# A change to a kernel

A Trainium2 kernel in raw Bass. Each change is traced through the code before it is run; then its result is given, and at the end why.

## The inputs

From the reference program:

~~~python
kernel_name = 'mk_prb_d1_jaxref_r8_73d949'
_drawn_inputs = setup_inputs
def setup_inputs(seed: int=0):
    np.random.seed(seed)
    _w = jnp.asarray
    def _L0_attn_setup():
        import jax, jax.numpy as jnp
        import numpy as np
        from math import sqrt
        ROPE_BASE = 6000.0
        def _rope_tables(seq_len, rope_dim, dtype):
            inv_freq = 1.0 / ROPE_BASE ** (jnp.arange(0, rope_dim, 2, dtype=jnp.float32) / rope_dim)
            t = jnp.arange(seq_len, dtype=jnp.float32)
            freqs = jnp.outer(t, inv_freq)
            emb = jnp.concatenate([freqs, freqs], axis=-1)
            return (jnp.cos(emb).astype(dtype), jnp.sin(emb).astype(dtype))
        def _rotate_half(x):
            x1, x2 = jnp.split(x, 2, axis=-1)
            return jnp.concatenate([-x2, x1], axis=-1)
        key = jax.random.key(seed)
        k1, k2, k3 = jax.random.split(key, 3)
        B, S, D = (2, 256, 128)
        H, DK = (16, 64)
        x = jax.random.normal(k1, (B, S, D), dtype=jnp.float32)
        W_qkv = jax.random.normal(k2, (3, H, DK, D), dtype=jnp.float32) * 0.02
        W_o = jax.random.normal(k3, (D, H * DK), dtype=jnp.float32) * 0.02
        return {'x': x, 'W_qkv': W_qkv, 'W_o': W_o}
    _L0_attn_in = _L0_attn_setup()
    def _L0_ffn_setup():
        import jax, jax.numpy as jnp
        import numpy as np
        TOP_K = 2
        key = jax.random.key(seed)
        ks = jax.random.split(key, 5)
        B, T, D, F, E = (2, 256, 128, 512, 8)
        x = jax.random.normal(ks[0], (B, T, D), dtype=jnp.float32)
        router_w = jax.random.normal(ks[1], (D, E + 1), dtype=jnp.float32) * 0.02
        router_b = jax.random.normal(ks[2], (E + 1,), dtype=jnp.float32) * 0.02
        w1 = jax.random.normal(ks[3], (E, D, F), dtype=jnp.float32) * 0.02
        w2 = jax.random.normal(ks[4], (E, F, D), dtype=jnp.float32) * 0.02
        return {'x': x, 'router_w': router_w, 'router_b': router_b, 'w1': w1, 'w2': w2}
    _L0_ffn_in = _L0_ffn_setup()
    _d = {'L0_attn_x': _L0_attn_in['x'], 'L0_attn_W_qkv': _L0_attn_in['W_qkv'], 'L0_attn_W_o': _L0_attn_in['W_o'], 'L0_ffn_router_w': _L0_ffn_in['router_w'], 'L0_ffn_router_b': _L0_ffn_in['router_b'], 'L0_ffn_w1': _L0_ffn_in['w1'], 'L0_ffn_w2': _L0_ffn_in['w2']}
    _x0 = _d['L0_attn_x']
    _d['L0_attn_x'] = jax.random.normal(jax.random.fold_in(jax.random.key(seed), 1), (32, 256, 128), dtype=_x0.dtype)
    del _x0
    return _d
def setup_inputs(seed=0):
    import zlib
    import numpy as np
    out = dict(_drawn_inputs(seed))
    spreads = {}
    factors = {'L0_ffn_router_b': 4.64,
     'L0_ffn_w1': 5.693,
     'L0_ffn_w2': 5.602,
     'L0_attn_W_qkv': 2.808,
     'L0_attn_W_o': 2.831}
    for name, (base, spread) in spreads.items():
        noise = np.random.default_rng([zlib.crc32(name.encode()), seed]).standard_normal(out[name].shape)
        drawn = base * np.exp(spread * noise) if base else spread * noise
        out[name] = jnp.asarray(drawn.astype(out[name].dtype))
    for name, factor in factors.items():
        out[name] = (out[name] * factor).astype(out[name].dtype)
    return out
~~~

## The kernel

This version passes the check below. Parts that the changes do not touch are left out, as marked.

~~~python
from contextlib import ExitStack
import concourse.bass as bass
from concourse import mybir
F32 = mybir.dt.float32
F16 = mybir.dt.float16
I16 = mybir.dt.int16
I32 = mybir.dt.int32
ALU = mybir.AluOpType
ACT = mybir.ActivationFunctionType
AX = mybir.AxisListType
P = 128
B, SEQ, D = 32, 256, 128
H, DK = 16, 64
ROPE = DK // 2
E, F = 8, 512
NT = B * SEQ // P
TPS = SEQ // P
GRP = 4
NG = H // GRP
FB = F // P
TOP = 2
MID = B // 2
PER = NT // MID
EARLY = 4
ET = 2 * P
MAX_T = NT * P // ET
TILES = TOP * NT * P // ET + E
SPARE = P
ROWS = SPARE + TILES * ET
BODY = 4
BITS = E.bit_length() - 1
ROW = D + 1
SENDS = 2
OUTPUTS = 3
LC = 16
NL = NT // LC
LQ = LC // 4
W_SCALE = 64.0
UNSCALE = 1.0 / W_SCALE
EPS = 1e-5
MASKED = 3.0e38
PW = P + 2 * P
PROLOGUE = [("rest", 0), ("rest", 1), ("rope", 0), ("rope", 1), ("rest", 2), ("rest", 3), ("rope", 2), ("rope", 3),
            ("v_low", 0), ("v_low", 1)]
PAIRS = H // 2
OPENERS = ((0, "rope", 0), (0, "rest", 0), (1, "rope", 1), (1, "rest", 1), (2, "v_high", 0), (2, "rest", 2),
           (3, "rope", 2), (3, "v_high", 1), (4, "rope", 3), (4, "rest", 3))
USUAL = ((0, "rope", 1), (0, "rest", 2), (1, "rope", 2), (1, "rest", 3), (2, "rope", 3), (2, "v_high", 0),
         (3, "v_high", 1), (4, "y", 0), (5, "y", 1))
AHEAD = ((3, "rest", 0), (6, "rope", 0), (7, "rest", 1))
AHEAD_OPENING = ((5, "rest", 0), (6, "rope", 0), (7, "rest", 1))
VALUES = ((6, "v_low", 0), (7, "v_low", 1))
PJ_BANKS = 2
ROPES = 4
STACKED = 16
LO_HI = ((1, 0), (0, 1), (0, 0))
T_LAG, PV_LAG, OUT_LAG, INV_LAG, SPLIT_LAG = 1, 2, 2, 3, 4
BACK = ((0, 0), (1, 0), (0, 1), (1, 1))
DVE_TURNED = (2, 4, 6, 8)
QUAD = 4
SUMS = 2 * QUAD
OPENING, FORMER, TURN, REOPEN, LATTER, FINAL = range(6)
FILLS = (OPENING, REOPEN)
def plan(b):
    nearer, further = b + 1 < B, b + 2 < B and b != MID - 1
    opening = b in (0, MID)
    steps = [(p, kind, j, b + 2) for p, kind, j in (AHEAD_OPENING if opening else AHEAD) if further]
    steps += [(p, kind, j, b if kind == "v_high" else b - 1 if kind == "y" else b + 1)
              for p, kind, j in (OPENERS if opening else USUAL) if nearer or kind in ("v_high", "y")]
    steps += [(p, kind, j, b + 1) for p, kind, j in VALUES if nearer]
    return sorted(steps, key=lambda step: step[0])
UNITS = [(None, None, kind, j, 0) for kind, j in PROLOGUE]
for _b in range(B):
    UNITS += [(_b, s, kind, j, of) for s, kind, j, of in plan(_b)]
    if _b in (MID - 1, B - 1):
        UNITS += [(_b, PAIRS, "y", t, _b) for t in range(TPS)]
def attention_and_experts(nc, x, wqk, wvo, rw, rb, experts, tables, sorted_x, sorted_y, out):
    with ExitStack() as ctx:
        def sb(name, shape, dt):
            return ctx.enter_context(nc.sbuf_tensor(name, shape, dt))
        def sem(name):
            return ctx.enter_context(nc.semaphore(name))
        acc = sb("acc", [P, NT, D], F32)
        xnT_hi = sb("xnT_hi", [P, NT * P], F16)
        xnT_lo = sb("xnT_lo", [P, NT * P], F16)
# ... lines 86 to 106 left out
        arena = sb("arena", [P, 26 * 1024 + 512], F32)
        def view(at, words, dt=F32):
            v = arena[:, at:at + words]
            return v if dt == F32 else v.bitcast(dt)
        STACK0, V, ROT, W, STACK1, PART, OT0, OT1, TURNED, ROPED, MASKS = (
            n * 1024 for n in (0, 4, 6, 7, 11, 15, 19, 21, 23, 24, 25))
# ... lines 113 to 141 left out
        probsT = sb("probsT", [P, 4, PW], F32)
        neg_max = sb("neg_max", [P, 4, TPS], F32)
        total = sb("total", [P, SUMS, TPS], F32)
        inv_total = sb("inv_total", [P, SUMS, TPS], F32)
        inv_parts = sb("inv_parts", [P, 2, SUMS, TPS], F16)
        ident_h = sb("ident_h", [P, P], F16)
        o_whole = sb("o_whole", [P, OUTPUTS, SEQ], F32)
        rot_q, rot_k = (view(ROT + i * 512, 2 * SEQ).rearrange("p (f t) -> p f t", f=2) for i in range(2))
        causal = sb("causal", [P, PW], F32)
        raw_e = [view((OT0 if e < EARLY else PART) + e % EARLY * 2 * F, 2 * F) for e in range(E)]
        w_all = view(W, E * 2 * F, F16).rearrange("p (e l k f) -> p e l k f", e=E, l=2, k=2)
        w_hi, w_lo = w_all[:, :, 0, :, :], w_all[:, :, 1, :, :]
        hid = [view(OT1 + i * 512, 512) for i in range(4)]
        hid_hi = [view(TURNED + i * 512, 512, F16).rearrange("p (f t) -> p f t", f=FB) for i in range(2)]
        hid_lo = [view(ROPED + i * 512, 512, F16).rearrange("p (f t) -> p f t", f=FB) for i in range(2)]
        xs = [view(OT0 + i * 2 * ROW, 2 * ROW).rearrange("p (k d) -> p k d", d=ROW) for i in range(BODY)]
        xs_hi = [view(OT0 + 8 * ROW + i * 128, 128, F16) for i in range(2)]
        xs_lo = [view(OT0 + 8 * ROW + 256 + i * 128, 128, F16) for i in range(2)]
        ys = [view(PART + i * 256, 256).rearrange("p (k d) -> p k d", d=D) for i in range(2)]
        bank = [ctx.enter_context(nc.psum_tensor(f"bank{i}", [P, 512], F32)) for i in range(8)]
        PJ, SC, TP = bank[0:2], bank[2:4], bank[4:6]
        PV = [b[:, 0:SEQ] for b in bank[6:8]]
        INV = [b[:, SEQ:2 * SEQ] for b in bank[6:8]]
        LG = bank[6:8]
        XB, HB, YB = bank[0:2], bank[2:6], bank[6:8]
        x_in = [sem(f"x_in{i}") for i in range(NL)]
        wqk_in, wvo_in, const_in = sem("wqk_in"), sem("wvo_in"), sem("const_in")
        raw_in = [sem(f"raw_in{e}") for e in range(E)]
        raw_hi, split = sem("raw_hi"), sem("split")
        zeroed, made = sem("zeroed"), sem("made")
        dv = sem("dv")
        mean_done, squared, var_done, rstd_done, xn_done = (sem(n) for n in ("mean_done", "squared", "var_done", "rstd_done", "xn_done"))
        xT_ready, xT_hi, xT_done, logits_ready, exp_logits = (sem(n) for n in ("xT_ready", "xT_hi", "xT_done", "logits_ready", "exp_logits"))
        logits_done, mixed = sem("logits_done"), sem("mixed")
        cleared, held_ready, behind_ready, routed = (sem(n) for n in ("cleared", "held_ready", "behind_ready", "routed"))
        normalised, send_ready, sent = sem("normalised"), sem("send_ready"), sem("sent")
        pj_ready = sem("pj_ready")
        rest_hi, rest_lo = sem("rest_hi"), sem("rest_lo")
        turn_done, rope_sum, rope_hi = (sem(n) for n in ("turn_done", "rope_sum", "rope_hi"))
        q_rope_lo, k_rope_lo = sem("q_rope_lo"), sem("k_rope_lo")
        v_ready = sem("v_ready")
        q_stacked = [sem(f"q_stacked{r}") for r in range(GRP)]
        k_stacked = [sem(f"k_stacked{r}") for r in range(GRP)]
        s_ready, s_masked, exp_done, inv_done, t_ready, pv_done = (sem(n) for n in (
            "s_ready", "s_masked", "exp_done", "inv_done", "t_ready", "pv_done"))
        inv_hi, inv_ready, inv_turned = (sem(n) for n in ("inv_hi", "inv_ready", "inv_turned"))
        t_out = [sem("t_out_dve"), sem("t_out_act")]
        o_out, o_scaled, o_hi, o_done = sem("o_out"), sem("o_scaled"), sem("o_hi"), sem("o_done")
        y_done = sem("y_done")
        early_scaled, early_low = sem("early_scaled"), sem("early_low")
        xs_in = [sem(f"xs_in{i}") for i in range(BODY)]
        xs_ready, xs_high, xs_done = (sem(n) for n in ("xs_ready", "xs_high", "xs_done"))
        h_ready, h_gelu, h_hi, h_hi_act, h_lo, y2_ready, y2_done = (sem(n) for n in (
            "h_ready", "h_gelu", "h_hi", "h_hi_act", "h_lo", "y2_ready", "y2_done"))
        ys_out = [sem(f"ys_out{i}") for i in range(2)]
        gated = sem("gated")
        gathered = [sem(f"gathered{i}") for i in range(len(BACK))]
        stored = sem("stored")
        block = ctx.enter_context(nc.Block())
        MADE = 7
        ZEROED = 3 + E + 1 + 3
        sent_rows = nc.dram_tensor("sent_rows_dram", (ROWS, ROW), F32, kind="Internal").ap()
        x_tiles = x.rearrange("b (t p) d -> p (b t) d", p=P)
        out_tiles = out.rearrange("b (t p) d -> p (b t) d", p=P)
        def head_rows(unit, c):
            g = 8 * (unit // 2) + 4 * (c // 2) + 2 * (unit % 2)
            dims = slice(c % 2 * 16, c % 2 * 16 + 16)
            return raw_qk[:, g:g + 2, :].rearrange("p g (r n) -> p r g n", r=GRP)[:, :, :, dims]
        WQK = [(4 * unit + c, head_rows(unit, c)) for unit in range(4) for c in range(4)]
        def by_head(w):
            return w.rearrange("p (r g n) -> p r g n", r=GRP, g=2)
        def evicted(b, s):
            before = sum(1 for turned in DVE_TURNED if turned <= s)
            return (t_out[0], 4 * b + before) if s in DVE_TURNED else (t_out[1], 12 * b + s + 1 - before)
        def past(b, p, lag):
            return (b, p - lag) if p >= lag else None if b in (0, MID) else (b - 1, p - lag + PAIRS)
        def former_samples(body):
            body(0, 0, OPENING)
            for b in range(1, MID - 1):
                body(b, b % 2, FORMER)
            body(MID - 1, 1, TURN)
        def latter_samples(body):
            body(MID, 0, REOPEN)
            for b in range(MID + 1, B - 1):
                body(b, b % 2, LATTER)
            body(B - 1, 1, FINAL)
        def units_at(b, p):
            return [(kind, j, of, u, PJ[u % PJ_BANKS]) for u, (at, period, kind, j, of) in enumerate(UNITS) if (at, period) == (b, p)]
        def due(b, p, lag):
            then = past(b, p, lag)
            return units_at(*then) if then else []
        def parts(kind, j):
            of, first_c = q_part if j < 2 else k_part, 0 if kind == "rope" else 2
            return [of[:, first_c:first_c + 2, l, j % 2, :] for l in range(2)]
        def both(psum):
            return psum[:].rearrange("p (c t) -> p c t", c=2)
        def read_out(kind, j, of):
            return {"rest": (rest_lo, 4 * of + j + 1), "rope": (turn_done, ROPES * of + j + 1), "v_low": (v_ready, 4 * of + j + 1),
                    "v_high": (v_ready, 4 * of + j + 3), "y": (y_done, 2 * of + j + 1)}[kind]
        def bank_free(u):
            _, _, kind, j, of = UNITS[u - PJ_BANKS]
            return read_out(kind, j, of)
        @block.sync
        def _(sp):
            for i in range(NL):
                sp.dma_start(acc[:, i * LC:(i + 1) * LC, :], x_tiles[:, i * LC:(i + 1) * LC, :]).then_inc(x_in[i], 16)
                if i == 1:
                    sp.dma_start(raw_qk.rearrange("p g n -> p (g n)"), wqk[:, 0:16 * P]).then_inc(wqk_in, 16)
            sp.dma_start(raw_vo, wvo).then_inc(wvo_in, 16)
            pair = sent_rows.rearrange("(k p) d -> p k d", p=P)
            sp.wait_ge(zeroed, ZEROED)
            for i in range(4):
                n = ROWS // P // 4
                at, k = i * n, n if i < 3 else ROWS // P - 3 * n
                sp.dma_start(pair[:, at:at + k, :], zero_rows.unsqueeze(1).broadcast_to([P, k, ROW])).then_inc(cleared, 16)
            sp.dma_start(sorted_y[0:SPARE, :], zero_rows[:, 0:D]).then_inc(cleared, 16)
            def load_expert(e):
                sp.dma_start(raw_e[e], experts[:, e * 2 * F:(e + 1) * 2 * F]).then_inc(raw_in[e], 16)
            def stack(of, to, done, r):
                sp.dma_start(to[:, r, :, :, :].rearrange("p l u n -> p (l u n)"),
                             of[32 * r:32 * r + 32, :, :, :, :].rearrange("p c l u n -> p c (l u n)")).then_inc(done[r], 16)
            def stack_q(n, parity):
                sp.wait_ge(rest_lo, 4 * n + 2)
                sp.wait_ge(q_rope_lo, 2 * n + 2)
                for r in range(GRP):
                    stack(q_part, q_stack[parity], q_stacked, r)
            def stack_k(n, parity):
                sp.wait_ge(rest_lo, 4 * n + 4)
                sp.wait_ge(k_rope_lo, 2 * n + 2)
                for r in range(GRP):
                    stack(k_part, k_stack[parity], k_stacked, r)
            sp.wait_ge(split, 3)
            for e in range(EARLY):
                load_expert(e)
            stack_q(0, 0)
            stack_k(0, 0)
            def sample(b, parity, at):
                if at == OPENING:
                    sp.wait_ge(routed, 1)
                    sp.wait_ge(cleared, 16 * 5)
                if at != FINAL:
                    stack_q(b + 1, 1 - parity)
                    stack_k(b + 1, 1 - parity)
                if at == TURN:
                    for r in range(GRP):
                        sp.wait_ge(q_stacked[r], STACKED * (b + 2))
                        sp.wait_ge(k_stacked[r], STACKED * (b + 2))
                    for e in range(EARLY, E):
                        load_expert(e)
# ... lines 291 to 294 left out
            def store_former(b):
                u = b - MID
                for t in range(TPS):
                    sp.wait_ge(gathered[2 + t], 32 * u + 16)
                tiles_at = slice(TPS * u, TPS * u + TPS) if isinstance(u, int) else bass.ds(TPS * u, TPS)
                sp.dma_start(out_tiles[:, tiles_at, :], acc[:, tiles_at, :]).then_inc(stored, 16)
            def store_own(b):
                sp.wait_ge(y_done, TPS * b + TPS)
                tiles_at = slice(TPS * b, TPS * b + TPS) if isinstance(b, int) else bass.ds(TPS * b, TPS)
                sp.dma_start(out_tiles[:, tiles_at, :], acc[:, tiles_at, :]).then_inc(stored, 16)
            former_samples(sample)
            def load(i, k):
                at = SPARE + i * ET
                sp.dma_start(xs[k], sent_rows[at:at + ET, :].rearrange("(k p) d -> p k d", p=P) if isinstance(i, int) else
                             sent_rows[bass.ds(at, ET), :].rearrange("(k p) d -> p k d", p=P)).then_inc(xs_in[k], 16)
            sp.wait_ge(sent, 16 * TOP * NT)
            sp.wait_ge(y_done, TPS * (MID - 1))
            for i in range(BODY):
                load(i, i)
            def body(n, last):
                for k in range(BODY):
                    i = BODY * n + k
                    sp.wait_ge(gated, i + 1)
                    at = SPARE + i * ET
                    rows = sorted_y[at:at + ET, :] if isinstance(i, int) else sorted_y[bass.ds(at, ET), :]
                    sp.dma_start(rows.rearrange("(k p) d -> p k d", p=P), ys[k % 2]).then_inc(ys_out[k % 2], 16)
                    if not last:
                        load(i + BODY, k)
            with sp.Fori(0, TILES // BODY - 1) as n:
                body(n, False)
            body(TILES // BODY - 1, True)
            latter_samples(sample)
            store_own(B - 1)
            sp.wait_ge(stored, 16 * 2 * (B - MID))
        @block.gpsimd
        def _(pool):
            pool.dma_start(rw_f[:], rw).then_inc(const_in, 16)
            pool.dma_start(rb_all[:], rb.rearrange("(a e) -> a e", a=1).broadcast_to([P, E + 1])).then_inc(const_in, 16)
            half_rope = ROPE // 2
            for rot, n in ((rot_q, 0), (rot_k, 1)):
                for f, row in ((0, 0), (1, half_rope)):
                    pool.dma_start(rot[:, f, :], tables[n, row:row + half_rope, f * SEQ:(f + 1) * SEQ].unsqueeze(0)
                                   .broadcast_to([P // half_rope, half_rope, SEQ])).then_inc(const_in, 16)
            nc.gpsimd.memset(ident[:], 0.0).then_inc(zeroed, 1)
            nc.gpsimd.memset(causal[:], 0.0).then_inc(zeroed, 1)
            nc.gpsimd.memset(half[:], -0.5).then_inc(zeroed, 1)
            for e in range(E + 1):
                nc.gpsimd.memset(rank[:, e:e + 1], float(E + 1 - e)).then_inc(zeroed, 1)
            nc.gpsimd.memset(below, 1.0).then_inc(zeroed, 1)
            nc.gpsimd.memset(ones, 1.0).then_inc(zeroed, 1)
            nc.gpsimd.memset(zero_rows, 0.0).then_inc(zeroed, 1)
            pool.wait_ge(zeroed, ZEROED)
            nc.gpsimd.affine_select(out=ident[:], in_=ident[:], compare_op=ALU.not_equal, fill=1.0, base=0,
                                    pattern=[[-1, P]], channel_multiplier=1).then_inc(made, 1)
# ... lines 349 to 351 left out
            nc.gpsimd.affine_select(out=below, in_=below, compare_op=ALU.is_gt, fill=0.0, base=0,
                                    pattern=[[1, P]], channel_multiplier=-1).then_inc(made, 1)
            nc.gpsimd.iota(lane_i[:], pattern=[[0, 1]], base=0, channel_multiplier=1).then_inc(made, 1)
            nc.gpsimd.iota(grid_i, pattern=[[1, TILES]], base=0, channel_multiplier=0).then_inc(made, 1)
            pool.wait_ge(made, MADE - 1)
            nc.gpsimd.tensor_copy(ident_h[:], ident[:]).then_inc(made, 1)
            for i in range(NL):
                ts = slice(i * LC, (i + 1) * LC)
                pool.wait_ge(var_done, i + 1)
                nc.gpsimd.tensor_tensor(rstd[:, ts], small[:, 0, ts], half[:, ts], ALU.pow).then_inc(rstd_done, 1)
            def rope_add(j, m):
                if j >= 2:
                    pool.wait_ge(q_rope_lo, 2 * m + j - 1)
                elif not (isinstance(m, int) and m == 0):
                    pool.wait_ge(k_rope_lo, 2 * m + j - 1)
                pool.wait_ge(turn_done, ROPES * m + j + 1)
                r = roped[j % 2]
                nc.gpsimd.tensor_tensor(r[:, 0, :], by_cos[:, 0, :], by_sin[:, 1, :], ALU.subtract)
                nc.gpsimd.tensor_tensor(r[:, 1, :], by_cos[:, 1, :], by_sin[:, 0, :], ALU.add).then_inc(rope_sum, 1)
            for j in range(ROPES):
                rope_add(j, 0)
            for e in range(EARLY):
                pool.wait_ge(raw_hi, 4 + e)
                nc.gpsimd.tensor_scalar(raw_e[e], raw_e[e], W_SCALE, 1.0, ALU.mult, ALU.mult).then_inc(early_scaled, 1)
            for e in range(EARLY):
                pool.wait_ge(early_scaled, e + 1)
                nc.gpsimd.tensor_tensor(w_lo[:, e, :, :], raw_e[e].rearrange("p (k f) -> p k f", k=2), w_hi[:, e, :, :],
                                        ALU.subtract).then_inc(early_low, 1)
            def o_split(J, j, parity):
                whole = o_whole[:, J % OUTPUTS, :]
                pool.wait_ge(o_scaled, J + 1)
                hi, lo = ot_hi[parity][:, j, :], ot_lo[parity][:, j, :]
                nc.gpsimd.tensor_copy(hi, whole).then_inc(o_hi, 1)
                pool.wait_ge(o_hi, J + 1)
                nc.gpsimd.tensor_tensor(lo, whole, hi, ALU.subtract).then_inc(o_done, 1)
            def q_rope_low(j, m):
                pool.wait_ge(rope_hi, ROPES * m + j + 1)
                hi, lo = parts("rope", j)
                nc.gpsimd.tensor_tensor(lo, roped[j % 2], hi, ALU.subtract).then_inc(q_rope_lo, 1)
            def normalise_row(b, i):
                tile = PER * b + i
                if tile >= SENDS:
                    pool.wait_ge(sent, 16 * TOP * (tile - SENDS + 1))
                nc.gpsimd.tensor_scalar(stage[:, i % SENDS, 0:D], acc[:, tile, :], neg_mean[:, tile:tile + 1], rstd[:, tile:tile + 1],
                                        ALU.add, ALU.mult).then_inc(normalised, 1)
                nc.gpsimd.tensor_copy(stage[:, i % SENDS, D:ROW], gates[:, tile, 0:1]).then_inc(send_ready, 1)
            def send(b, k):
                i, n = k // TOP, k % TOP
                tile = PER * b + i
                pool.wait_ge(sent, 16 * (TOP * tile + n))
                if n > 0:
                    nc.gpsimd.tensor_copy(stage[:, i % SENDS, D:ROW], gates[:, tile, n:n + 1]).then_inc(send_ready, 1)
                pool.wait_ge(send_ready, TOP * tile + n + 1)
                pool.wait_ge(normalised, tile + 1)
                nc.gpsimd.indirect_dma_start(
                    out=sent_rows, out_offset=bass.IndirectOffsetOnAxis(ap=slots[:, tile, n:n + 1], axis=0),
                    in_=stage[:, i % SENDS, :], in_offset=None).then_inc(sent, 16)
            def gate(i, k):
                pool.wait_ge(y2_done, i + 1)
                for j in range(ET // P):
                    last = nc.gpsimd.tensor_scalar(ys[k % 2][:, j, :], ys[k % 2][:, j, :], xs[k][:, j, D:ROW], 1.0, ALU.mult, ALU.mult)
                last.then_inc(gated, 1)
            def gather(b, k):
                u = b - MID
                t, n = BACK[k % 4]
                tile = (TPS * u if k < 4 else TPS * b) + t
                if n > 0:
                    pool.wait_ge(gathered[t], 32 * u + 16 * (k // 4) + 16)
                elif k >= 4:
                    pool.wait_ge(mixed, b + 1)
                nc.gpsimd.indirect_dma_start(
                    out=acc[:, tile, :], out_offset=None, in_=sorted_y[0:ROWS, :], compute_op=ALU.add,
                    in_offset=bass.IndirectOffsetOnAxis(ap=slots[:, tile, n:n + 1], axis=0)).then_inc(gathered[k % 4], 16)
            pool.wait_ge(routed, 1)
            pool.wait_ge(cleared, 16 * 5)
            def sample(b, parity, at):
                for p in range(PAIRS):
                    then = past(b, p, SPLIT_LAG)
                    if then:
                        o_split(8 * then[0] + then[1], then[1], then[0] % 2)
                    for kind, j, of, u, psum in due(b, p, 2):
                        if kind == "rope" and j < 2:
                            q_rope_low(j, of)
                    if b < MID:
                        if p % TOP == 0:
                            normalise_row(b, p // TOP)
                        send(b, p)
                    else:
                        gather(b, p)
                    for kind, j, of, u, psum in units_at(b, p):
                        if kind == "rope":
                            rope_add(j, of)
            def rest_of(b):
                for p in range(PAIRS - SPLIT_LAG, PAIRS):
                    o_split(8 * b + p, p, b % 2)
            former_samples(sample)
            rest_of(MID - 1)
            for i in range(TILES):
                gate(i, i % BODY)
            for done in ys_out:
                pool.wait_ge(done, 16 * TILES // 2)
            latter_samples(sample)
            rest_of(B - 1)
        @block.scalar
        def _(act):
            def raw(dst, src):
                nc.scalar.activation(dst, src, ACT.Copy, scale=W_SCALE).then_inc(raw_hi, 1)
            def square(i):
                act.wait_ge(mean_done, i + 1)
                for t in range(LC):
                    at = i * LC + t
                    last = nc.scalar.activation(xn[i % 2][:, t, :], acc[:, at, :], ACT.Square, bias=neg_mean[:, at:at + 1],
                                                accum_out=small[:, 2, at:at + 1])
                last.then_inc(squared, 1)
            def xT_high(i):
                for q in range(LQ):
                    n = i * LQ + q
                    act.wait_ge(xT_ready, n + 1)
                    nc.scalar.activation(xnT_hi[:, n * 512:(n + 1) * 512], bank[n % 4][:], ACT.Copy).then_inc(xT_hi, 1)
# ... lines 471 to 485 left out
            def rest_high(j, u, psum, m, staged_before):
                if staged_before:
                    if j % 2 == 0:
                        for done in (q_stacked if j < 2 else k_stacked):
                            act.wait_ge(done, STACKED * m)
                act.wait_ge(pj_ready, u + 1)
                nc.scalar.activation(parts("rest", j)[0], both(psum), ACT.Copy,
                                     scale=-UNSCALE / 8 if j < 2 else UNSCALE).then_inc(rest_hi, 1)
            def rope_high(j, m):
                act.wait_ge(rope_sum, ROPES * m + j + 1)
                nc.scalar.activation(parts("rope", j)[0], roped[j % 2], ACT.Copy).then_inc(rope_hi, 1)
            def v_copy(kind, t, u, psum, done):
                if done is not None:
                    act.wait_ge(pv_done, done)
                act.wait_ge(pj_ready, u + 1)
                at = 0 if kind == "v_low" else 512
                nc.scalar.activation(v_sb[:, t, at:at + 512], psum[:], ACT.Copy, scale=UNSCALE).then_inc(v_ready, 1)
# ... lines 503 to 511 left out
            def split_high(e):
                act.wait_ge(raw_in[e], 16)
                nc.scalar.activation(w_hi[:, e, :, :], raw_e[e].rearrange("p (k f) -> p k f", k=2),
                                     ACT.Copy, scale=W_SCALE).then_inc(raw_hi, 1)
            for e in range(EARLY):
                split_high(e)
            def t_evict(G, s):
                act.wait_ge(t_ready, G + 1)
                if not (isinstance(G, int) and G < 4):
                    act.wait_ge(pv_done, G - 3)
                nc.scalar.activation(probsT[:, s % 4, :], TP[s % 2][:, 0:PW], ACT.Copy).then_inc(t_out[1], 1)
            def o_copy(J, j):
                act.wait_ge(inv_turned, J + 1)
                if J >= OUTPUTS:
                    act.wait_ge(o_done, J - OUTPUTS + 1)
                nc.scalar.activation(o_whole[:, J % OUTPUTS, :], PV[j % 2], ACT.Copy).then_inc(o_out, 1)
            def exps(b, s, at_first):
                G = 16 * b + s
                act.wait_ge(s_masked, G + 1)
                if not (at_first and s < 4):
                    act.wait_ge(t_ready, G - 3)
                if not (at_first and s < SUMS) and s % QUAD == 0:
                    act.wait_ge(inv_done, G // QUAD - 1)
                for t, (at, w) in enumerate(((0, P), (P, 2 * P))):
                    last = nc.scalar.activation(probs[:, s % 4, at:at + w], masked[:, s % 4, at:at + w], ACT.Exp,
                                                bias=neg_max[:, s % 4, t:t + 1], scale=-1.0,
                                                accum_out=total[:, s % SUMS, t:t + 1])
                last.then_inc(exp_done, 1)
            def sample(b, parity, at):
                if at == OPENING:
                    act.wait_ge(early_low, EARLY)
                for p in range(PAIRS):
# ... lines 544 to 549 left out
                    if at == REOPEN and p == 0:
                        for done in ys_out:
                            act.wait_ge(done, 16 * TILES // 2)
                    for kind, j, of, u, psum in units_at(b, p):
                        if kind == "rest":
# ... lines 555 to 560 left out
            def turned(then):
                if then:
                    for s in (2 * then[1], 2 * then[1] + 1):
                        if s not in DVE_TURNED:
                            t_evict(16 * then[0] + s, s % 4)
            def rest_of(b):
                turned((b, 6))
                o_copy(8 * b + 5, 5)
                turned((b, 7))
                o_copy(8 * b + 6, 6)
                o_copy(8 * b + 7, 7)
# ... lines 572 to 576 left out
            def xs_part(i, k):
                act.wait_ge(xs_ready, i + 1)
                if not (isinstance(i, int) and i < 2):
                    act.wait_ge(h_ready, 2 * i - 2)
                nc.scalar.activation(xs_hi[k % 2], XB[k % 2][:, 0:ET], ACT.Copy).then_inc(xs_high, 1)
            def output(i, k, first):
                act.wait_ge(y2_ready, i + 1)
                if not first:
                    act.wait_ge(ys_out[k % 2], 16 * (i // 2) if isinstance(i, int) else 8 * (i - k % 2))
                nc.scalar.activation(ys[k % 2].rearrange("p k d -> p (k d)"), YB[k % 2][:, 0:ET], ACT.Copy).then_inc(y2_done, 1)
            def body(n, first, last):
                for k in range(BODY):
                    i = BODY * n + k
                    if not (last and k == BODY - 1):
                        xs_part(i + 1, k + 1)
                    for j in range(2):
                        act.wait_ge(h_ready, 2 * i + j + 1)
                        if not (first and k < 2):
                            act.wait_ge(h_lo, 2 * i + j - 3)
                        nc.scalar.activation(hid[k % 2 * 2 + j], HB[k % 2 * 2 + j][:], ACT.Gelu, scale=UNSCALE).then_inc(h_gelu, 1)
                    act.wait_ge(h_gelu, 2 * i + 2)
                    if not (first and k < 2):
                        act.wait_ge(y2_ready, i - 1)
                    nc.scalar.activation(hid_hi[k % 2][:, 2:4, :].rearrange("p f t -> p (f t)"), hid[k % 2 * 2 + 1],
                                         ACT.Copy).then_inc(h_hi_act, 1)
                    if not (first and k == 0):
                        output(i - 1, (k - 1) % BODY, first and k <= 2)
# ... lines 604 to 612 left out
        def _(dve):
            steps = [0]
            def step(ins):
                steps[0] += 1
                ins.then_inc(dv, 1)
                dve.wait_ge(dv, steps[0])
            def low(dst, src, hi, n):
                dve.wait_ge(raw_hi, n)
                return nc.vector.scalar_tensor_tensor(dst, src, W_SCALE, hi, ALU.mult, ALU.subtract)
            def xT_low(i):
                for q in range(LQ):
                    n = i * LQ + q
                    dve.wait_ge(xT_hi, n + 1)
                    nc.vector.tensor_tensor(xnT_lo[:, n * 512:(n + 1) * 512], bank[n % 4][:],
                                            xnT_hi[:, n * 512:(n + 1) * 512], ALU.subtract).then_inc(xT_done, 1)
            def means(i):
                ts = slice(i * LC, (i + 1) * LC)
                dve.wait_ge(x_in[i], 16)
                step(nc.vector.reduce_sum(small[:, 1, ts], acc[:, ts, :], axis=AX.X))
                nc.vector.tensor_scalar(neg_mean[:, ts], small[:, 1, ts], -1.0 / D, None, ALU.mult).then_inc(mean_done, 1)
            def normalise(i):
                ts = slice(i * LC, (i + 1) * LC)
                dve.wait_ge(squared, i + 1)
                nc.vector.tensor_scalar(small[:, 0, ts], small[:, 2, ts], 1.0 / D, EPS, ALU.mult, ALU.add).then_inc(var_done, 1)
                if i >= 1:
                    xT_low(i - 1)
                dve.wait_ge(rstd_done, i + 1)
                for t in range(LC):
                    at = i * LC + t
                    last = nc.vector.tensor_scalar(xn[i % 2][:, t, :], acc[:, at, :], neg_mean[:, at:at + 1], rstd[:, at:at + 1],
                                                   ALU.add, ALU.mult)
                last.then_inc(xn_done, 1)
# ... lines 645 to 659 left out
            def per_expert(v):
                return v.unsqueeze(2).broadcast_to([P, NT, E + 1])
# ... lines 662 to 735 left out
            def router_mix():
                step(nc.vector.tensor_tensor(small[:, 0, :], skip, rstd[:], ALU.mult))
                step(nc.vector.tensor_tensor(small[:, 1, :], small[:, 0, :], neg_mean[:], ALU.mult))
                step(nc.vector.tensor_scalar(small[:, 2, :], small[:, 0, :], 1.0, None, ALU.add))
                nc.vector.tensor_copy(small[:, 3, :], small[:, 2, :]).then_inc(routed, 1)
            def row(v, tile):
                return v[:, tile, :] if isinstance(tile, int) else v[:, bass.ds(tile, 1), :].rearrange("p a d -> p (a d)")
            def mix(b):
                if b < MID:
                    dve.wait_ge(normalised, TPS * b + TPS)
                for t in range(TPS):
                    tile = b * TPS + t
                    a = row(acc, tile)
                    last = nc.vector.tensor_scalar(a, a, row(small[:, 2, :].unsqueeze(2), tile),
                                                   row(small[:, 1, :].unsqueeze(2), tile), ALU.mult, ALU.add)
                last.then_inc(mixed, 1)
            def turn(j, u, psum, m):
                rot = rot_q if j < 2 else rot_k
                cos, sin = (rot[:, f, :].unsqueeze(1).broadcast_to([P, 2, SEQ]) for f in range(2))
                dve.wait_ge(pj_ready, u + 1)
                if not (isinstance(m, int) and m == 0 and j == 0):
                    dve.wait_ge(rope_sum, ROPES * m + j)
                nc.vector.tensor_tensor(by_cos, both(psum), cos, ALU.mult)
                nc.vector.tensor_tensor(by_sin, both(psum), sin, ALU.mult).then_inc(turn_done, 1)
            def rest_low(j, psum, m):
                dve.wait_ge(rest_hi, 4 * m + j + 1)
                hi, lo = parts("rest", j)
                nc.vector.scalar_tensor_tensor(lo, both(psum), -UNSCALE / 8 if j < 2 else UNSCALE, hi,
                                               ALU.mult, ALU.subtract).then_inc(rest_lo, 1)
            def rope_low(j, m):
                dve.wait_ge(rope_hi, ROPES * m + j + 1)
                hi, lo = parts("rope", j)
                nc.vector.tensor_tensor(lo, roped[j % 2], hi, ALU.subtract).then_inc(q_rope_lo if j < 2 else k_rope_lo, 1)
# ... lines 769 to 784 left out
            def masks(b, s):
                dve.wait_ge(s_ready, 8 * b + s // 2 + 1)
                if not (b == 0 and s < 4):
                    dve.wait_ge(exp_done, 16 * b + s - 2)
                for i in range(2):
                    for t, (at, w) in enumerate(((0, P), (P, 2 * P))):
                        last = nc.vector.tensor_tensor_reduce(
                            out=masked[:, (s + i) % 4, at:at + w], in0=SC[i][:, at:at + w], in1=causal[:, at:at + w],
                            scale=1.0, scalar=MASKED, op0=ALU.add, op1=ALU.min, accum_out=neg_max[:, (s + i) % 4, t:t + 1])
                    last.then_inc(s_masked, 1)
            def invert(N, n):
                dve.wait_ge(exp_done, QUAD * N + QUAD)
                of = slice(n % 2 * QUAD, n % 2 * QUAD + QUAD)
                inv, hi, lo = inv_total[:, of, :], inv_parts[:, 0, of, :], inv_parts[:, 1, of, :]
                nc.vector.reciprocal(inv, total[:, of, :]).then_inc(inv_done, 1)
                if N >= 2:
                    dve.wait_ge(inv_turned, 2 * N - 2)
                dve.wait_ge(inv_done, N + 1)
                nc.vector.tensor_scalar(hi, inv, W_SCALE, None, ALU.mult).then_inc(inv_hi, 1)
                dve.wait_ge(inv_hi, N + 1)
                nc.vector.scalar_tensor_tensor(lo, inv, W_SCALE, hi, ALU.mult, ALU.subtract).then_inc(inv_ready, 1)
            def t_evict(G, s):
                dve.wait_ge(t_ready, G + 1)
                if not (isinstance(G, int) and G < 4):
                    dve.wait_ge(pv_done, G - 3)
                nc.vector.tensor_copy(probsT[:, s % 4, :], TP[s % 2][:, 0:PW]).then_inc(t_out[0], 1)
            def o_scale(J, j):
                dve.wait_ge(o_out, J + 1)
                dve.wait_ge(inv_turned, J + 1)
                whole = o_whole[:, J % OUTPUTS, :]
                nc.vector.scalar_tensor_tensor(whole, INV[j % 2], UNSCALE, whole, ALU.mult, ALU.mult).then_inc(o_scaled, 1)
            def y_add(b, t, u, psum, former):
                if former:
                    dve.wait_ge(mixed, b + 1)
                else:
                    dve.wait_ge(gathered[2 + t], 32 * (b - MID) + 32)
                dve.wait_ge(pj_ready, u + 1)
                a = row(acc, b * TPS + t)
                nc.vector.scalar_tensor_tensor(a, psum[:, 0:D], UNSCALE, a, ALU.mult, ALU.add).then_inc(y_done, 1)
            def split_low(e):
                low(w_lo[:, e, :, :].rearrange("p k f -> p (k f)"), raw_e[e],
                    w_hi[:, e, :, :].rearrange("p k f -> p (k f)"), 4 + e).then_inc(split, 1)
            def turned(then):
                if then:
                    for s in (2 * then[1], 2 * then[1] + 1):
                        if s in DVE_TURNED:
                            t_evict(16 * then[0] + s, s % 4)
# ... lines 832 to 858 left out
            def rest_of(b, at):
                o_scale(8 * b + 5, 5)
                invert(4 * b + 3, 3)
                o_scale(8 * b + 6, 6)
                if at == TURN:
                    mix(b)
                o_scale(8 * b + 7, 7)
                for kind, j, of, u, psum in units_at(b, PAIRS):
                    y_add(b, j, u, psum, at == TURN)
# ... lines 868 to 872 left out
            def xs_part(i, k):
                dve.wait_ge(xs_high, i + 1)
                if not (isinstance(i, int) and i < 2):
                    dve.wait_ge(h_ready, 2 * i - 2)
                nc.vector.tensor_tensor(xs_lo[k % 2], XB[k % 2][:, 0:ET], xs_hi[k % 2], ALU.subtract).then_inc(xs_done, 1)
# ... lines 878 to 890 left out
            def body(n, first, last):
                for k in range(BODY):
                    i = BODY * n + k
                    if not (last and k == BODY - 1):
                        xs_part(i + 1, k + 1)
                    hidden_parts(i, k, first)
# ... lines 897 to 904 left out
        def _(pe):
            mm = nc.tensor.matmul
            def split3(dst, a_hi, a_lo, b_hi, b_lo, start=True, stop=True):
                mm(dst, a_hi, b_lo, start=start, stop=False)
                mm(dst, a_lo, b_hi, start=False, stop=False)
                return mm(dst, a_hi, b_hi, start=False, stop=stop)
            pe.wait_ge(made, 3)
            def logits(i):
                pe.wait_ge(xT_done, (i + 1) * LQ)
                pe.wait_ge(split, 1)
                for t in range(i * LC, (i + 1) * LC):
                    at = t % (NT // 2) * (E + 1)
                    ts = slice(t * P, (t + 1) * P)
                    last = split3(LG[t // (NT // 2)][:, at:at + E + 1], xnT_hi[:, ts], xnT_lo[:, ts], rw_hi[:], rw_lo[:])
                return last
# ... lines 920 to 971 left out
            def transposes(b, p, at_first):
                for s in (2 * p, 2 * p + 1):
                    pe.wait_ge(exp_done, 16 * b + s + 1)
                    if not (at_first and p == 0):
                        pe.wait_ge(*(evicted(b, s - 2) if p else evicted(b - 1, s - 2 + H)))
                    for k in range(3):
                        last = nc.tensor.transpose(TP[s % 2][:, k * P:(k + 1) * P], probs[:, s % 4, k * P:(k + 1) * P], ident[:])
                    last.then_inc(t_ready, 1)
            def turn_sums(b, j):
                if j % 2 == 0:
                    pe.wait_ge(inv_ready, 4 * b + j // 2 + 1)
                for t in range(TPS):
                    for l in range(2):
                        for i in range(2):
                            of = inv_parts[:, l, 2 * j % SUMS + i, t:t + 1].broadcast_to([P, DK])
                            last = mm(INV[j % 2][64 * i:64 * i + 64, t * P:(t + 1) * P], of, ident_h[:], start=(l == 0), stop=(l == 1))
                last.then_inc(inv_turned, 1)
            def attend(b, j, at):
                if j % 4 == 0:
                    pe.wait_ge(v_ready, 4 * b + (2 if j == 0 else 4))
                if at == REOPEN and j == 0:
                    pe.wait_ge(y2_done, TILES)
                if not (at == OPENING and j < 2):
                    pe.wait_ge(o_scaled, 8 * b + j - 1)
# ... lines 996 to 1016 left out
            def rest_of(b, at):
                turn_sums(b, 5)
                transposes(b, 7, False)
                attend(b, 6, at)
                turn_sums(b, 6)
                attend(b, 7, at)
                turn_sums(b, 7)
                for kind, j, of, u, psum in units_at(b, PAIRS):
                    unit(kind, j, of, of % 2, psum, bank_free(u))
            former_samples(sample)
            rest_of(MID - 1, TURN)
            def tokens(i, k):
                if not (isinstance(i, int) and i < 2):
                    pe.wait_ge(xs_done, i - 1)
                pe.wait_ge(xs_in[k % BODY], 4 * (i - k % BODY) + 16)
                for j in range(ET // P):
                    last = nc.tensor.transpose(XB[k % 2][:, j * P:(j + 1) * P], xs[k % BODY][:, j, 0:D], ident[:])
                last.then_inc(xs_ready, 1)
            def expert_weights(w, e, which, at):
                return w[:, bass.ds(e, 1), which, at].rearrange("p a n -> p (a n)")
            def hidden(e, k):
                for j in range(2):
                    for f in range(2):
                        fs = slice((2 * j + f) * P, (2 * j + f + 1) * P)
                        last = split3(HB[k % 2 * 2 + j][:, f * ET:(f + 1) * ET], expert_weights(w_hi, e, 0, fs),
                                      expert_weights(w_lo, e, 0, fs), xs_hi[k % 2], xs_lo[k % 2])
                    last.then_inc(h_ready, 1)
            def down(i, e, k, first):
                pe.wait_ge(h_lo, 2 * i + 2)
                if not first:
                    pe.wait_ge(y2_done, i - 1)
                for j in range(ET // P):
                    ts = slice(j * P, (j + 1) * P)
                    for fb in range(FB):
                        ds = slice(fb * D, (fb + 1) * D)
                        last = split3(YB[k % 2][:, ts], hid_hi[k % 2][:, fb, ts], hid_lo[k % 2][:, fb, ts],
                                      expert_weights(w_hi, e, 1, ds), expert_weights(w_lo, e, 1, ds),
                                      start=(fb == 0), stop=(fb == FB - 1))
                last.then_inc(y2_ready, 1)
# ... lines 1056 to 1084 left out
def rotation_tables(np):
    inv = (1.0 / np.power(np.float32(6000.0), np.arange(0, ROPE, 2, dtype=np.float32) / np.float32(ROPE))).astype(np.float32)
    angle = np.outer(np.arange(SEQ, dtype=np.float32), inv).astype(np.float32)
    angle = np.concatenate([angle, angle], axis=1).T.astype(np.float64)
    sign = np.where(np.arange(ROPE) < ROPE // 2, -1.0, 1.0)[:, None]
    one = np.concatenate([np.cos(angle).astype(np.float32), (sign * np.sin(angle)).astype(np.float32)], axis=1)
    one = np.tile(one, (GRP, 1))
    return np.stack([one * np.float32(-UNSCALE / 8), one * np.float32(UNSCALE)]).astype(np.float32)
def kernel(**inputs):
# ... lines 1094 to 1100 left out
    for which in (0, 1):
        for part in (slice(0, ROPE), slice(ROPE, DK)):
            groups += [wqkv[which, GRP * g:GRP * g + GRP, part].reshape(P, D) for g in range(NG)]
    for which in (0, 1):
# ... lines 1105 to 1119 left out
    args = [nc.dram_tensor(f"{n}_dram", a.shape, F32, kind="ExternalInput").ap() for n, a in arrays.items()]
    out = nc.dram_tensor("out_dram", (B, SEQ, D), F32, kind="ExternalOutput").ap()
    sorted_x, sorted_y = (nc.dram_tensor(n, (ROWS, D), F32, kind="Internal").ap() for n in ("sorted_x_dram", "sorted_y_dram"))
# ... lines 1123 to 1126 left out
~~~

## The check

Each version is built for the chip and then run in the instruction-level simulator with its race detector on. The run must end, and the outputs must be finite and agree with the reference within bounds. A version can fail by a data race, a semaphore race, a deadlock, NaN or inf, wrong values, a read of memory that it has not written, or a refusal by the build. The simulator fills memory that was never written with NaN and refuses most reads of bytes that still belong to an earlier tile.

## Change 1, to the kernel above

~~~diff
--- before.py
+++ after.py
@@ -47,8 +47,7 @@
            (3, "rope", 2), (3, "v_high", 1), (4, "rope", 3), (4, "rest", 3))
 USUAL = ((0, "rope", 1), (0, "rest", 2), (1, "rope", 2), (1, "rest", 3), (2, "rope", 3), (2, "v_high", 0),
          (3, "v_high", 1), (4, "y", 0), (5, "y", 1))
-AHEAD = ((3, "rest", 0), (6, "rope", 0), (7, "rest", 1))
-AHEAD_OPENING = ((5, "rest", 0), (6, "rope", 0), (7, "rest", 1))
+AHEAD = ((5, "rest", 0), (6, "rope", 0), (7, "rest", 1))
 VALUES = ((6, "v_low", 0), (7, "v_low", 1))
 PJ_BANKS = 2
 ROPES = 4
@@ -64,7 +63,7 @@
 def plan(b):
     nearer, further = b + 1 < B, b + 2 < B and b != MID - 1
     opening = b in (0, MID)
-    steps = [(p, kind, j, b + 2) for p, kind, j in (AHEAD_OPENING if opening else AHEAD) if further]
+    steps = [(p, kind, j, b + 2) for p, kind, j in AHEAD if further]
     steps += [(p, kind, j, b if kind == "v_high" else b - 1 if kind == "y" else b + 1)
               for p, kind, j in (OPENERS if opening else USUAL) if nearer or kind in ("v_high", "y")]
     steps += [(p, kind, j, b + 1) for p, kind, j in VALUES if nearer]
@@ -157,6 +156,7 @@
         xs = [view(OT0 + i * 2 * ROW, 2 * ROW).rearrange("p (k d) -> p k d", d=ROW) for i in range(BODY)]
         xs_hi = [view(OT0 + 8 * ROW + i * 128, 128, F16) for i in range(2)]
         xs_lo = [view(OT0 + 8 * ROW + 256 + i * 128, 128, F16) for i in range(2)]
+        gate_rows = view(MASKS, 2 * BODY).rearrange("p (i k) -> p i k", k=2)
         ys = [view(PART + i * 256, 256).rearrange("p (k d) -> p k d", d=D) for i in range(2)]
         bank = [ctx.enter_context(nc.psum_tensor(f"bank{i}", [P, 512], F32)) for i in range(8)]
         PJ, SC, TP = bank[0:2], bank[2:4], bank[4:6]
@@ -194,7 +194,7 @@
         h_ready, h_gelu, h_hi, h_hi_act, h_lo, y2_ready, y2_done = (sem(n) for n in (
             "h_ready", "h_gelu", "h_hi", "h_hi_act", "h_lo", "y2_ready", "y2_done"))
         ys_out = [sem(f"ys_out{i}") for i in range(2)]
-        gated = sem("gated")
+        gates_kept, gated = sem("gates_kept"), sem("gated")
         gathered = [sem(f"gathered{i}") for i in range(len(BACK))]
         stored = sem("stored")
         block = ctx.enter_context(nc.Block())
@@ -314,12 +314,14 @@
             def body(n, last):
                 for k in range(BODY):
                     i = BODY * n + k
+                    if not last:
+                        sp.wait_ge(xs_ready, i + 1)
+                        sp.wait_ge(gates_kept, i + 1)
+                        load(i + BODY, k)
                     sp.wait_ge(gated, i + 1)
                     at = SPARE + i * ET
                     rows = sorted_y[at:at + ET, :] if isinstance(i, int) else sorted_y[bass.ds(at, ET), :]
                     sp.dma_start(rows.rearrange("(k p) d -> p k d", p=P), ys[k % 2]).then_inc(ys_out[k % 2], 16)
-                    if not last:
-                        load(i + BODY, k)
             with sp.Fori(0, TILES // BODY - 1) as n:
                 body(n, False)
             body(TILES // BODY - 1, True)
@@ -406,10 +408,14 @@
                 nc.gpsimd.indirect_dma_start(
                     out=sent_rows, out_offset=bass.IndirectOffsetOnAxis(ap=slots[:, tile, n:n + 1], axis=0),
                     in_=stage[:, i % SENDS, :], in_offset=None).then_inc(sent, 16)
+            def keep_gates(i, k):
+                pool.wait_ge(xs_in[k], 4 * (i - k) + 16)
+                nc.gpsimd.tensor_copy(gate_rows[:, k, :], xs[k][:, :, D]).then_inc(gates_kept, 1)
             def gate(i, k):
                 pool.wait_ge(y2_done, i + 1)
+                pool.wait_ge(gates_kept, i + 1)
                 for j in range(ET // P):
-                    last = nc.gpsimd.tensor_scalar(ys[k % 2][:, j, :], ys[k % 2][:, j, :], xs[k][:, j, D:ROW], 1.0, ALU.mult, ALU.mult)
+                    last = nc.gpsimd.tensor_scalar(ys[k % 2][:, j, :], ys[k % 2][:, j, :], gate_rows[:, k, j:j + 1], 1.0, ALU.mult, ALU.mult)
                 last.then_inc(gated, 1)
             def gather(b, k):
                 u = b - MID
@@ -446,7 +452,11 @@
                     o_split(8 * b + p, p, b % 2)
             former_samples(sample)
             rest_of(MID - 1)
+            for i in range(2):
+                keep_gates(i, i)
             for i in range(TILES):
+                if i + 2 < TILES:
+                    keep_gates(i + 2, (i + 2) % BODY)
                 gate(i, i % BODY)
             for done in ys_out:
                 pool.wait_ge(done, 16 * TILES // 2)
~~~

### Trace

1. Hunks in order:
   - `AHEAD` takes the opening timetable, and `AHEAD_OPENING` goes. In ordinary samples unit ("rest", 0, b+2) moves from period 3 to 5. This shifts unit numbers u, and so PJ bank parity and `pj_ready` targets.
   - `plan` uses the single table.
   - New `gate_rows`: arena words 25600..25607, viewed as [P, 4, 2] F32.
   - New semaphore `gates_kept`.
   - SP expert `body`: `load(i + BODY, k)` moves before the wait on `gated`, behind `xs_ready` and `gates_kept`.
   - Pool: `keep_gates` copies column D of `xs[k]`, and `gate` scales by `gate_rows[:, k, j:j + 1]`.
   - Pool expert loop: `keep_gates` runs two tiles ahead.

2. Timetable, b = 1. The old order was p3: rest0(3), v_high1; p4: y0; p5: y1; p6: rope0(3), v_low0; p7: rest1(3), v_low1. The new order is p3: v_high1; p4: y0; p5: rest0(3), y1; then p6 and p7 as before. Every engine derives u from the same `UNITS` list, so banks and `pj_ready` agree. `read_out` counts need order within a kind. Rest order is rest2(2), rest3(2), rest0(3), rest1(3), which matches `4 * of + j + 1`. The y and v orders are unchanged.

3. Can the new bank distances lock? New pairs by u-2 are v_high1(p3) after rope3(p2), y0(p4) after v_high0(p2), rest0(p5) after v_high1(p3), y1(p5) after y0(p4), and rope0(p6) after rest0(p5). A rest unit reused one period later already occurred: rest2(p0) before rest3(p1). So did y1(p5) before v_low0(p6). The DVE call sites are in the omitted part of `sample`, so only the distances can be compared. No printed wait closes a cycle.

4. Is q_part protected at the new period? `rest_high` for j = 0 waits `act.wait_ge(done, STACKED * m)`. With b = 1, m = 3, that is 48, reached by stack_q(0), stack_q(1) and stack_q(2). SP issues stack_q(2) in sample 1 after `rest_lo` 10 and `q_rope_lo` 6. The rope 1 unit of sample 2 is in period 0 and its low part on Pool is in period 2. The wait is met by earlier work. rope0(3) stays in period 6, after rest0(3) in ACT order, so its write of q_part still follows the same stacked wait. At b = 14, m = 16 gives rest0(16) in period 5. At b = 15 and b = 30 `further` is false, and b = 16 keeps its own old timetable.

5. Sizes: TILES = 2*64*128/256 + 8 = 72, giving 18 bodies of 4. The xs views take 8*129 = 1032 words from OT0, and `xs_hi` begins exactly there. `gate_rows` is 8 words inside an arena of 27136, so the build has room.

6. Operands. `xs[k][:, :, D]` is [P, 2] with step 129, and the target [P, 2] is dense. Both are SBUF and legal on Pool. The scalar operand `gate_rows[:, k, j:j + 1]` is [P, 1] F32. Column D of each row arrives by the load from `sent_rows`, which was zeroed and then sent. Nothing unwritten is read.

7. xs reload. For i = 0, k = 0, SP waits `xs_ready` 1 and `gates_kept` 1, then issues load(4, 0). Readers of xs[0] are the PE transposes of columns 0:D, ended by `xs_ready`, and `keep_gates(0)`, ended by `gates_kept`. `gate` no longer reads xs. For i = 33, k = 1, the waits are 34 and 34, then load(37, 1). In the last body, 68..71, nothing is loaded. The overwrite is ordered.

8. `xs_in[k]` targets. Pool waits `4 * (i - k) + 16`: i = 0 gives 16; i = 37, k = 1 gives 160, ten loads of that slot; i = 71, k = 3 gives 288, eighteen loads. Could a later load help meet an earlier wait? load(i + 4) is issued only after both consumers of tile i have passed their waits, so one DMA per slot semaphore is in flight.

9. Does the run-ahead deadlock? Before gate(i), Pool needs load(i+2). SP issues that in iteration i-2, after `gated` i-2 (gate(i-3)), `gates_kept` i-1 (keep(i-2)) and `xs_ready` i-1. Take i = 2: load(4) needs keep(0) and xs_ready 1, and both came earlier. At i = 69, keep(71) needs load(71) from SP iteration 67, which needs gate(66). At i = 70 and 71 no keep is issued. Outputs need `ys_out` two tiles back, which depends on gates already run. No cycle.

10. Slots of `gate_rows`: keep(i+2) overwrites slot (i+2) % 4, last read by gate(i-2), earlier on Pool. Both touch the same partitions, hence the same Q7 core, with gate(i-1) between. The read in gate(i) after keep(i) is behind `pool.wait_ge(gates_kept, i + 1)`. This orders.

11. Who else owns words 25600..25607? The region is `MASKS`, the last offset, and the arena runs 26*1024+512 - 25*1024 = 1536 words past it. `masked` has four slots of PW = 384 words: exactly 1536. Its declaration is in the omitted lines 113 to 141, but the name and exact size point to `masked` lying there. Slot 0 then starts at word 25600, under `gate_rows`.

12. Entering the expert phase: can keep_gates(0) overwrite live scores? Readers of `masked` are the ACT exps. Pool's `rest_of(15)` waits `o_scaled` 128, which follows `inv_turned` 128, then `inv_ready` 64, then `exp_done` 256. Every exp of the first half is complete, and the DVE writers precede those. Entry is ordered.

13. Leaving the phase: what orders masks(16, 0) on DVE after the last `gate` reads? gate(71) waits `y2_done` 72 and then reads gate_rows words 6 and 7. masks(16, 0) writes `masked[:, 0, 0:128]`, covering words 0..7. Its printed waits are `s_ready` 8*16 + 0 + 1 = 129 and `exp_done` 16*16 + 0 - 2 = 254. The second was met in sample 15. The first comes from PE scores of sample 16.

14. Does that PE increment imply gate(71)? PE waits `y2_done` TILES only in `attend` at REOPEN, for the PV banks. `y2_done` 72 would anyway only say that ACT filled ys, since gate(71) starts from that same value. Scores use banks 2 and 3, the former HB banks, and q_stack[0] in STACK0, which the expert weights (words 7168..15359) leave intact. Neither needs `gated`. The body of `scores` is left out.

15. Other carriers of `gated`. SP waits `gated` 72 and then stores ys into `sorted_y`, which increments `ys_out`. ACT at REOPEN waits `ys_out`, since its rope parts go where ys lay; Pool waits `ys_out` itself. DVE's rest_low follows `rest_hi` and so inherits this. The printed parts of `masks`, though, carry no such link. Its place relative to rest_low in DVE's `sample` is left out, yet the first masks feed the first exps and naturally come first. Before the change DVE needed no such link, because `gate` read only `xs` and `ys`, not the `MASKS` region. The change adds Pool reads there and no wait on the reopening side.

16. Is the overlap real in time? After down(71), PE may go to scores while ACT copies 256 columns and Pool then runs two tensor_scalar ops. DVE may write score values into words 6 and 7 before or during gate(71). Even if the timing is kind, nothing printed orders the pair. gate(70) and words 4 and 5 are in a similar position.

17. Weighing. The timetable, reload, counts and operands close. The one fault found is Pool's read of `gate_rows` in gate(71) against DVE's `masked` write for sample 16, a data race met at the reopening. It rests on `masked` occupying `MASKS` and on no omitted wait in DVE's `sample` or PE's `scores`. Both are likely from the printed sizes and waits but not shown. The forecast is a data race, with a pass the main alternative.

Verdict before the run: it fails with a data race (chance of passing: 40 in 100).

### Result

The version failed with a data race.

~~~text
RaceCondition: Single-core race (core 0)
WRITE(arena) without proper synchronization with prior op READ(arena) which is Pool instruction #793, but this WRITE is only synchronized with Pool instructions through #791.
Prior Instruction I-2609 :  PL TensorScalarPtr wait:S[gates_kept]>=1 out=[dt.float32@arena_set+15360:[[27136, 128], [1, 128]]] in=[dt.float32@arena_set+15360:[[27136, 128], [1, 128]], dt.float32@arena_set+25600:[[27136, 128], [1, 1]], 1] op0=AluOpType.mult reverse0=False op1=AluOpType.mult reverse1=False apply_transpose=False is_tensor_scalar_addr=False is_scalar_tensor_tensor=False is_tensor_tensor_scan=False negate_second_output=False 
Current Instruction I-2618 :  PL TensorCopy wait:S[xs_in0]>=32 out=[dt.float32@arena_set+25600:[[27136, 128], [1, 2]]] in=[dt.float32@arena_set+19584:[[27136, 128], [129, 2]]]  update:S[gates_kept]++1
~~~

## Why change 1 failed

Another version passed the same check. Against the failing version:

~~~diff
--- before.py
+++ after.py
@@ -156,7 +156,7 @@
         xs = [view(OT0 + i * 2 * ROW, 2 * ROW).rearrange("p (k d) -> p k d", d=ROW) for i in range(BODY)]
         xs_hi = [view(OT0 + 8 * ROW + i * 128, 128, F16) for i in range(2)]
         xs_lo = [view(OT0 + 8 * ROW + 256 + i * 128, 128, F16) for i in range(2)]
-        gate_rows = view(MASKS, 2 * BODY).rearrange("p (i k) -> p i k", k=2)
+        gate_rows = sb("gate_rows", [P, BODY, 2], F32)
         ys = [view(PART + i * 256, 256).rearrange("p (k d) -> p k d", d=D) for i in range(2)]
         bank = [ctx.enter_context(nc.psum_tensor(f"bank{i}", [P, 512], F32)) for i in range(8)]
         PJ, SC, TP = bank[0:2], bank[2:4], bank[4:6]
@@ -410,6 +410,8 @@
                     in_=stage[:, i % SENDS, :], in_offset=None).then_inc(sent, 16)
             def keep_gates(i, k):
                 pool.wait_ge(xs_in[k], 4 * (i - k) + 16)
+                if i >= BODY:
+                    pool.wait_ge(gated, i - BODY + 1)
                 nc.gpsimd.tensor_copy(gate_rows[:, k, :], xs[k][:, :, D]).then_inc(gates_kept, 1)
             def gate(i, k):
                 pool.wait_ge(y2_done, i + 1)
~~~

The message names one pair. I-2609 is the first multiply of `gate(0, 0)`: it reads its scalar at arena word 25600. I-2618 is `keep_gates(4, 0)`, with `xs_in0` at 32, writing words 25600 and 25601 again.

Pool issues `keep_gates(4, 0)` after `gate(0, 0)`, but its only wait is on `xs_in[k]`. Load 4 was released by `xs_ready` 1 and `gates_kept` 1, which cover the copy of tile 0 and not the multiply that reads the copy. Pool's own latest wait, `gates_kept` 2 in `gate(1, 1)`, proves the copy of tile 1, likely #791; the multiply is #793.

The message supplies the rule: issue order on Pool does not count as synchronization, so a slot's reader must be known complete before the rewrite. The repair's `pool.wait_ge(gated, i - BODY + 1)` asks for `gated` 1 at tile 4 and supplies that. Moving `gate_rows` out of the arena would not order this pair.

On a chip, both instructions' operands start at partition 0, and by the Trainium skill's GPSIMD reference each Q7 core finishes its share of one instruction before starting the next. Each core reads its slot before rewriting it, so only the checker objects; the wait makes explicit an order the core already keeps. A chip was not run.

The trace in hindsight. The forecast was right. The cause was wrong: the steps that decided it, 13 to 17, name `gate(71)` against `masks(16, 0)`, while the message names `gate(0)` against `keep_gates(4)`. Step 10 held the real pair and closed it with "This orders": true of one Q7 core, false for the checker, since `keep_gates(4)` has no wait beyond `xs_in[k]` and `gated` 1 is awaited nowhere on Pool. Step 17's "The one fault found" and "met at the reopening" fail likewise: the stop comes at tile 4 of 72. Step 11 guessed from left-out lines that `masked` fills `MASKS`, and steps 13 to 16 rest on that and on unseen waits. That second race was not run and stays unsettled; the passing version lacks it, having its own `gate_rows` tensor.

To carry over. When a change adds a small ring of slots written and read by the same Pool queue, check that each rewrite follows a semaphore wait or an explicit drain proving the slot's last reader complete; this race detector does not accept queue order, even where the Q7 core would keep it.
